# A change to a kernel

A Trainium2 kernel in raw Bass. Each change is traced through the code before it is run; then its result is given, and at the end why.

## The inputs

From the reference program:

~~~python
kernel_name = 'mk_seq_preln_d1_jaxref_r8_1cd66c'
~~~

The reference program's inputs, by name, type and shape:

~~~text
L0_attn_x: float32 [16, 256, 128]
L0_attn_Wq: float32 [8, 128, 128]
L0_attn_bq: float32 [8, 128]
L0_attn_Wk: float32 [8, 128, 128]
L0_attn_bk: float32 [8, 128]
L0_attn_Wv: float32 [8, 128, 128]
L0_attn_bv: float32 [8, 128]
L0_attn_Wo: float32 [8, 128, 128]
L0_attn_bo: float32 [8, 128]
L0_attn_g1: float32 [8, 128]
L0_attn_be1: float32 [8, 128]
L0_attn_g2: float32 [8, 128]
L0_attn_be2: float32 [8, 128]
L0_attn_W1: float32 [8, 128, 512]
L0_attn_c1: float32 [8, 512]
L0_attn_W2: float32 [8, 512, 128]
L0_attn_c2: float32 [8, 128]
L0_attn_gf: float32 [128]
L0_attn_bef: float32 [128]
L0_ffn_gamma: float32 [128]
L0_ffn_beta: float32 [128]
L0_ffn_router_w: float32 [8, 128]
L0_ffn_W1: float32 [8, 128, 512]
L0_ffn_W2: float32 [8, 512, 128]
~~~

## The kernel

This version passes the check below. Parts that the changes do not touch are left out, as marked.

~~~python
from contextlib import ExitStack
import numpy as np
import concourse.bass as bass
from concourse import mybir
F32 = mybir.dt.float32
F32R = mybir.dt.float32r
ALU = mybir.AluOpType
ACT = mybir.ActivationFunctionType
AX = mybir.AxisListType
P = 128
LAYERS = 8
EXPERTS = 8
HEADS, HEAD = 16, 8
FF = 4
HALVES = 8
T = 4
N = T * P
SLOTS = HALVES // 2
# ... lines 19 to 24 left out
KVW = P + HEADS
# ... lines 26 to 40 left out
XW = P + 2
# ... lines 42 to 45 left out
RING, YB, XROW = 8, 22, 4
# ... lines 47 to 54 left out
N_BLOCKS = sum(STAGE)
SECOND_GROUP = FIRST[GROUPS[1][0]]
# ... lines 57 to 62 left out
R_GIN, R_BIN, R_BO = 0, 1, 2
R_G1, R_B1, R_C2 = 3, 4, 5
R_BK = 6
def wait(eng, sem, count):
    if not isinstance(count, int) or count > 0:
        eng.wait_ge(sem, count)
def upto(l, s, h, per=1, base=0):
    return l * (HALVES * per) + per * (2 * s + h + 1 + base)
# ... lines 71 to 96 left out
BLOCK = 32
QUADRANTS = P // BLOCK
def swapped(l, s):
    return l * SLOTS + s >= 0 and MOVED[l * SLOTS + s]
def flipped(l, s):
    return l * SLOTS + s >= 0 and FLIPPED[l * SLOTS + s]
def moves_upto(l, s, h=1):
# ... lines 104 to 109 stand in the diff
        i -= 1
    return flips_upto(i, 1) if i >= 0 else HALVES
def build(nc, x, rows, cols, wqkv, wo, w1, w2, router, out):
    ctx = ExitStack()
    with ctx:
        def sb(name, shape, dt=F32):
            return ctx.enter_context(nc.sbuf_tensor(name, shape, dt))
        def sem(name):
            return ctx.enter_context(nc.semaphore(name))
        psum = ctx.enter_context(nc.psum_tensor("psum", [P, 8, 512], F32))
        def ps(b):
            return psum[:, b, :]
        def pair_tiles(b):
            return psum[:, b:b + 2, :].rearrange("p b (t n) -> p (b t) n", t=2)
# ... lines 124 to 154 left out
        heads = sb("heads", [P, EXPERTS, N])
        qt = [heads[:, h, :] for h in two]
# ... lines 157 to 162 left out
        att = [heads[:, 4 + h, :].rearrange("p (t n) -> p t n", t=T) for h in two]
        att_t = [heads[:, 6 + h, :] for h in two]
        w2_all = heads[:, :, :].rearrange("p e (c n) -> p e c n", c=FF)
        s1 = [sb(f"s1{h}", [P, T, P]) for h in two]
        s2 = [sb(f"s2{h}", [P, T, P]) for h in two]
        x1_hi = [sb(f"x1_hi{h}", [P, N], F32R) for h in two]
        x1_lo = [sb(f"x1_lo{h}", [P, N], F32R) for h in two]
        res_f = [sb(f"res_f{h}", [P, T, P]) for h in two]
        hid = [sb(f"hid{h}", [P, FF, N]) for h in two]
# ... lines 172 to 178 left out
        r_raw = sb("r_raw", [P, EXPERTS])
        r_sc = sb("r_sc", [P, EXPERTS])
        r_bias = sb("r_bias", [P, 2, EXPERTS])
        bef = sb("bef", [P, P])
# ... lines 183 to 195 left out
        xrow = [sb(f"xrow{k}", [P, 2, T, XW]) for k in range(XROW)]
# ... lines 197 to 223 left out
        summed = sb("summed", [1, EXPERTS, EXPERTS])
# ... lines 225 to 248 left out
        end_gin, end_bin, end_g1 = row[:, 0:1, R_BO, :], row[:, 0:1, R_C2, :], row[:, 1:2, R_BO, :]
        spill = nc.dram_tensor("spill", (P, QUADRANTS, 2 * N // QUADRANTS), F32, kind="Internal").ap()
        blocks = xrow[0][:, :, :, :].rearrange("p h t c -> p (h t c)")[:, 0:2 * N]
        def gathered(h):
            return feature[:, :, :].rearrange("p h n -> p (h n)").rearrange(
                "p (q h t i) -> p h t q i", q=QUADRANTS, h=2, t=T)[:, h]
        def in_order(rows):
# ... lines 256 to 261 stand in the diff
            if k < 2 * T:
# ... lines 263 to 266 left out
        def loaded(u, k):
            if k == 0:
                return xt_lo[:, u].bitcast(F32).rearrange("p (t n) -> p t n", t=T)
            return res_a[:, u] if u >= T else hid[u % 2][:, 2 + u // 2].rearrange("p (t n) -> p t n", t=T)
# ... lines 271 to 277 stand in the diff
        const_step, const_done, rows_summed = sem("const_step"), sem("const_done"), sem("rows_summed")
        qkv_scaled, qkv_split = sem("qkv_scaled"), sem("qkv_split")
        w1_scaled, w1_split = sem("w1_scaled"), sem("w1_split")
        gain_done, gain1_done = sem("gain_done"), sem("gain1_done")
        boff_done, bias_mm, bias_done = sem("boff_done"), sem("bias_mm"), sem("bias_done")
        q_mm, kvp_mm, kvm_mm, att_mm, attt_mm = (sem(n) for n in ("q_mm", "kvp_mm", "kvm_mm", "att_mm", "attt_mm"))
        wo_mm, t1_mm, w1_mm, w2_mm, t2_mm = (sem(n) for n in ("wo_mm", "t1_mm", "w1_mm", "w2_mm", "t2_mm"))
        q_rel, q_exp, k_rel, k_exp, attt_sb = (sem(n) for n in ("q_rel", "q_exp", "k_rel", "k_exp", "attt_sb"))
        exp_table, gelu_table = sem("exp_table"), sem("gelu_table")
        turned_done, spilled, swapped_in = sem("turned_done"), sem("spilled"), sem("swapped_in")
        x1_hi_done, hid_done, xt_hi_done = sem("x1_hi_done"), sem("hid_done"), sem("xt_hi_done")
        kt_done, v_done, qt_done, k_done, kv_done = (sem(n) for n in ("kt_done", "v_done", "qt_done", "k_done", "kv_done"))
        den_done, rec_done, att_done = sem("den_done"), sem("rec_done"), sem("att_done")
        s1_done, stat1_done, mv1_done, x1_done, x1_lo_done = (sem(n) for n in ("s1_done", "stat1_done", "mv1_done", "x1_done", "x1_lo_done"))
        s2_done, stat2_done, mv2_done, x2_done, xt_lo_done = (sem(n) for n in ("s2_done", "stat2_done", "mv2_done", "x2_done", "xt_lo_done"))
# ... lines 293 to 300 stand in the diff
        r_prep, rb_mm, rb_done, r_mm, r_sub, r_ex, r_step = (
            sem(n) for n in ("r_prep", "rb_mm", "rb_done", "r_mm", "r_sub", "r_ex", "r_step"))
        member_done, count_done, rank_mm, over_done, slot_done, table_done = (
            sem(n) for n in ("member_done", "count_done", "rank_mm", "over_done", "slot_done", "table_done"))
        filled, w12_all_in, w1_copied = sem("filled"), sem("w12_all_in"), sem("w1_copied")
        sent = [sem(f"sent{k}") for k in range(XROW)]
# ... lines 307 to 314 left out
        LAST = LAYERS - 1
        def times(k, ring, n):
            return (n - k + ring - 1) // ring if n > k else 0
        def flip_bank(u):
# ... lines 319 to 325 stand in the diff
            def load_raw(l):
# ... lines 327 to 336 left out
            def set_wo(l):
                if l < LAST:
                    wait(sp, wo_mm, upto(l, -1, 1))
                sp.dma_start((this_wo if l < LAST else last_wo)[:, :], wo[bass.ds(l, 1)].rearrange("l p n -> (l p) n")
                             ).then_inc(wo_in if l < LAST else last_in, 16)
# ... lines 342 to 345 left out
            def set_w2(l):
                if l < LAST:
                    wait(sp, w2_mm, upto(l, -1, 1))
                sp.dma_start(this_w2[:, :, :] if l < LAST else last_w2,
                             w2[bass.ds(l, 1)].rearrange("l (c p) n -> (l p) c n", p=P)
                             ).then_inc(w2_in if l < LAST else last_in, 16)
            def load_rows(l, ring):
# ... lines 353 to 355 left out
                sp.dma_start(row[:, ring:ring + 1].rearrange("p l r n -> p (l r n)"),
                             rows[bass.ds(l, 1)].rearrange("l n -> (l n)").partition_broadcast(P)).then_inc(row_in, 16)
            sp.dma_start(x_all[:, 0], x[0]).then_inc(x_in[0], 16)
            sp.dma_start(col[:, :], cols).then_inc(col_in, 16)
            load_raw(0)
            sp.dma_start(x_all[:, 1], x[1]).then_inc(x_in[1], 16)
# ... lines 362 to 369 stand in the diff
                    return
                sp.wait_ge(turned_done, moves_upto(l, s))
                if any(MOVED[:l * SLOTS + s]):
                    sp.wait_ge(xt_lo_done, flipped_upto(l, s, 0) - 1)
                sp.dma_start(spill.rearrange("p f c -> p (f c)"), blocks).then_inc(spilled, 16)
                sp.wait_ge(spilled, 16 * (moves_upto(l, s) // 2))
                for f in range(QUADRANTS):
                    sp.dma_start(
# ... lines 378 to 391 stand in the diff
                swap_blocks(l, -2)
                load_rows(l + 1, 1 - ring)
# ... lines 394 to 419 stand in the diff
            sp.dma_start(w1_all, w1_near).then_inc(w12_all_in, 16)
            sp.wait_ge(wo_mm, upto(LAST, 3, 1))
# ... lines 422 to 490 left out
        def _(pool):
# ... lines 492 to 595 left out
            def inv_std2(l, s, h):
                inv_std(2 + h, mv2_done, var2_done, pow2_done, rstd2_done, upto(l, s, h, base=8),
                        x2_done, upto(l, s - 1, h, base=8))
            def rows_of(kind, ring):
                return row[:, ring:ring + 1, kind, :].to_broadcast([P, T, P])
            def sum_rows(l, ring):
                wait(pool, row_in, l * 16 + 16)
                for kind, other in ((R_BIN, R_BO), (R_B1, R_C2)):
                    r = row[:, ring, kind, :]
                    g.tensor_tensor(r, r, row[:, ring, other, :], ALU.add).then_inc(rows_summed, 4)
# ... lines 606 to 615 left out
            def scale_resid(l, s, h):
                u = half_at(l, s, h)
                if final(l, s):
                    pool.wait_ge(last_in, 80)
                r = end_gin.to_broadcast([P, T, P]) if final(l, s) else rows_of(R_GIN, (layer_at(l, s) + 1) % 2)
                wait(pool, x2_done, upto(l, s, h, base=8))
                wait(pool, s1_done, upto(l, s, h))
                g.tensor_tensor(res_a[:, u], s2[h][:, :, :], r, ALU.mult).then_inc(resa_mul, 1)
            def offset_resid(l, s, h):
                u = half_at(l, s, h)
                r = end_bin.to_broadcast([P, T, P]) if final(l, s) else rows_of(R_BIN, (layer_at(l, s) + 1) % 2)
# ... lines 627 to 633 stand in the diff
                g.tensor_scalar(boff[:, :], ones[:, :], col[:, C_BETA:C_BETA + 1], 0.0, ALU.mult, ALU.add).then_inc(r_prep, 1)
            def start(u):
                inv_std(2 + u, mv2_done, var2_done, pow2_done, rstd2_done, u + 1)
            def start_resid(u):
                pool.wait_ge(x2_done, u + 1)
                g.tensor_tensor(res_a[:, u], first_norm(u), rows_of(R_BIN, 0), ALU.add).then_inc(resa_done, 1)
# ... lines 640 to 651 left out
            wait(pool, rows_summed, 8)
            for u in range(HALVES // 2):
# ... lines 654 to 660 stand in the diff
            steps = [0]
# ... lines 662 to 675 left out
            def lo_moved(l, s, h):
                wait(pool, xt_hi_done, flipped_upto(l, s, h))
                wait(pool, xt_lo_done, flipped_upto(l, s, h) - 1)
                u = half_at(l, s, h)
                g.tensor_tensor(in_order(xt_lo[:, u]), gathered(h), in_order(xt_hi[:, u].bitcast(F32)),
                                ALU.subtract).then_inc(xt_lo_done, 1)
            def slot(l, ring, s, first, last):
                p1, p2 = not first or s >= 1, not first or s >= 2
                if p1:
                    inv_std1(l, s - 1, 0)
                    inv_std1(l, s - 1, 1)
                    if first and s == 1:
                        for u in range(HALVES // 2, HALVES):
# ... lines 689 to 699 stand in the diff
                if s == 1:
                    if not last:
# ... lines 702 to 714 left out
                if 1 <= l < 1 + HALVES // SLOTS:
# ... lines 716 to 722 stand in the diff
                    offset_resid(l, s - 2, 0)
                if swapped(l, s - 3):
# ... lines 725 to 734 stand in the diff
# ... lines 735 to 770 left out
        def _(act):
            a = nc.scalar
            def load_table(func, column, loaded, count):
                wait(act, loaded, count)
                a.activation(warm[:, column:column + 1], ones[:, 0:1], func).then_inc(loaded, 1)
# ... lines 776 to 784 left out
            def phi_k(l, s, h):
                wait(act, kt_done, upto(l, s, h))
                wait(act, k_done, upto(l, s - 1, h))
                a.activation(ek[h][:, :, :], kt[h][:, :, :], ACT.Relu, scale=-1.0).then_inc(k_rel, 1)
                wait(act, k_rel, upto(l, s, h))
                a.activation(ek[h][:, :, :], ek[h][:, :, :], ACT.Exp, scale=-1.0).then_inc(k_exp, 1)
# ... lines 791 to 797 stand in the diff
                    wait(act, resa_done, HALVES)
                for c in range(FF):
# ... lines 800 to 806 stand in the diff
                wait(act, wo_mm, upto(l, s - 1, h))
                a.activation(att_t[h][:, :], ps(2 * h), ACT.Copy).then_inc(attt_sb, 1)
            def split_xt(l, s, h):
                wait(act, t2_mm, pe_flips_upto(l, s, h))
                wait(act, kvp_mm, upto(l, s, h))
                a.activation(xt_hi[:, half_at(l, s, h)], ps(4 + h), ACT.Copy).then_inc(xt_hi_done, 1)
# ... lines 813 to 825 left out
            def norm1(l, s, h):
                wait(act, rstd1_done, upto(l, s, h))
                scale_rows(h, s1[h], s1[h], x1_done)
            def norm2(l, s, h):
                wait(act, rstd2_done, upto(l, s, h, base=8))
                scale_rows(2 + h, s2[h], s2[h], x2_done)
# ... lines 832 to 838 left out
            def start(u):
                act.wait_ge(rstd2_done, u + 1)
                scale_rows(2 + u, x_all[:, u], first_norm(u), x2_done)
            def start_split(u):
                wait(act, t2_mm, u + 1)
                a.activation(xt_hi[:, u], ps(START_BANK[u]), ACT.Copy).then_inc(xt_hi_done, 1)
# ... lines 845 to 851 left out
# ... lines 852 to 866 stand in the diff
                if first and s == 0:
# ... lines 868 to 873 left out
                if p1:
                    load_table(ACT.Gelu, 0, gelu_table, l * SLOTS + (s - 1))
                    split_x1(l, s - 1, 1)
# ... lines 877 to 888 stand in the diff
                    norm2(l, s - 2, 1)
                    return
                flips = p2 and flipped(l, s - 2)
                if flips:
                    split_xt(l, s - 2, 0)
                if p2:
                    norm2(l, s - 2, 1)
# ... lines 896 to 907 stand in the diff
                    a.activation(xrow[u % XROW][:, 0, t, 0:P], x_all[:, u, t, :], ACT.Identity,
# ... lines 909 to 997 left out
        def _(dve):
# ... lines 999 to 1017 left out
            def queries(l, s, h):
                wait(dve, q_exp, upto(l, s, h))
                wait(dve, att_mm, upto(l, s - 1, h))
                d.scalar_tensor_tensor(out=qt[h][:, :], in0=ps(3 * h), scalar=bq_one[:, bass.ds(layer_at(l, s), 1)],
                                       in1=eq[h][:, :], op0=ALU.add, op1=ALU.max).then_inc(qt_done, 1)
            def keys(l, s, h):
                wait(dve, k_exp, upto(l, s, h))
                d.scalar_tensor_tensor(out=kt[h][:, :, :], in0=kt[h][:, :, :], scalar=1.0,
                                       in1=ek[h][:, :, :], op0=ALU.add, op1=ALU.max).then_inc(k_done, 1)
            def mask_kv(l, s, h):
                wait(dve, kvm_mm, upto(l, s, h))
                wait(dve, att_mm, upto(l, s - 1, h))
                src = ps(1 + h).rearrange("p (q n) -> p q n", q=2)
                d.tensor_tensor(kv[h][:, :, 0:P], src[:, :, 0:P],
                                mask[:, 0:P].unsqueeze(1).to_broadcast([P, 2, P]), ALU.mult)
                d.tensor_tensor(kv[h][:, :, P:KVW], src[:, :, P:P + 1].to_broadcast([P, 2, HEADS]),
                                mask[:, P:KVW].unsqueeze(1).to_broadcast([P, 2, HEADS]), ALU.mult).then_inc(kv_done, 1)
# ... lines 1035 to 1041 stand in the diff
                wait(dve, rec_done, upto(l, s, h))
                d.tensor_tensor(att[h][:, :, :].rearrange("p t (a c) -> p t a c", c=HEAD),
                                src[:, :, 0:P].rearrange("p t (a c) -> p t a c", c=HEAD),
                                rec[h][:, :, :].unsqueeze(3).to_broadcast([P, T, HEADS, HEAD]), ALU.mult
                                ).then_inc(att_done, 1)
            def add_res1(l, s, h):
# ... lines 1048 to 1052 left out
                d.tensor_tensor(s1[h][:, :, :], ps(7 - h).rearrange("p (t n) -> p t n", t=T), res_a[:, u],
                                ALU.add).then_inc(s1_done, 1)
            def moments1(l, s, h):
                wait(dve, s1_done, upto(l, s, h))
                wait(dve, rstd1_done, upto(l, s - 1, h))
                moments(h, s1[h], stat1_done, mv1_done, upto(l, s, h))
# ... lines 1059 to 1065 stand in the diff
                wait(dve, resf_done, upto(l, s, h))
                if flipped(l, s - 1):
# ... lines 1068 to 1076 left out
            def moments2(l, s, h):
                wait(dve, s2_done, upto(l, s, h))
                wait(dve, rstd2_done, upto(l, s - 1, h, base=8))
                moments(2 + h, s2[h], stat2_done, mv2_done, upto(l, s, h, base=8))
            def low_part(u, b):
                d.tensor_tensor(xt_lo[:, u], ps(b), xt_hi[:, u].bitcast(F32), ALU.subtract).then_inc(xt_lo_done, 1)
            def lo_xt(l, s, h):
                wait(dve, xt_hi_done, flipped_upto(l, s, h))
                wait(dve, xt_lo_done, flipped_upto(l, s, h) - 1)
                low_part(half_at(l, s, h), 4 + h)
            def turn(l, s, h):
# ... lines 1088 to 1097 stand in the diff
                d.tensor_tensor(kvb, b[:, 0:2 * P].rearrange("p (a b) -> p a b", a=2), kvb, ALU.add)
# ... lines 1099 to 1103 left out
            def start(u):
                dve.wait_ge(x_in[u], 16)
                moments(2 + u, x_all[:, u], stat2_done, mv2_done, u + 1)
            def start_lo(u):
                wait(dve, xt_hi_done, u + 1)
                low_part(u, START_BANK[u])
# ... lines 1110 to 1185 left out
            def sum_moments(u):
                dve.wait_ge(outer_done, u + 1)
                half_moments(1, u, x_all, mvg_done)
            def slot(l, ring, s, first, last):
                p1, p2 = not first or s >= 1, not first or s >= 2
                flips = p2 and flipped(l, s - 2)
# ... lines 1192 to 1197 stand in the diff
                queries(l, s, 0)
                keys(l, s, 0)
# ... lines 1200 to 1492 left out
        def _(pe):
            t_ = nc.tensor
            def three(out_, a_hi, a_lo, b_hi, b_lo):
                t_.matmul(out_, a_hi, b_hi, start=True, stop=False)
                t_.matmul(out_, a_hi, b_lo, start=False, stop=False)
                return t_.matmul(out_, a_lo, b_hi, start=False, stop=True)
            def project(l, s, h, first, last):
                u, of = half_at(l, s, h), layer_at(l, s)
                qkv = next_qkv if of == LAST else this_qkv
                if begins_layer(l, s) and h == 0:
                    if first or of == LAST:
                        pe.wait_ge(qkv_split, of * 8 + 8)
# ... lines 1505 to 1517 stand in the diff
                    b = ps((1, 4)[h] + t // 2)[:, (t % 2) * 256:(t % 2) * 256 + 256]
                    tile = slice(t * P, (t + 1) * P)
                    ins = three(b, xt_hi[:, u, tile], xt_lo[:, u, tile], qkv[:, 0, P:QKV], qkv[:, 1, P:QKV])
                ins.then_inc(kvp_mm, 1)
            def key_value(l, s, h):
# ... lines 1523 to 1528 left out
                ins.then_inc(kvm_mm, 1)
# ... lines 1530 to 1541 stand in the diff
                for t in range(T):
                    ins = t_.transpose(ps(b)[:, t * P:(t + 1) * P], src[:, t, :], ident[:, :])
                return ins
            def flips(u):
                pe.wait_ge(outer_done, u + 1)
# ... lines 1547 to 1555 left out
            def flip_att(l, s, h):
                wait(pe, att_done, upto(l, s, h))
                flip(2 * h, att[h]).then_inc(attt_mm, 1)
            def out_proj(l, s, h):
                of = layer_at(l, s)
# ... lines 1561 to 1577 stand in the diff
                if begins_layer(l, s) and h == 0:
                    if of == LAST:
                        pe.wait_ge(w1_split, LAYERS * 8)
                    else:
                        wait(pe, w1_in, of * 16 + 16)
# ... lines 1583 to 1595 stand in the diff
            def ff_down(l, s, h, between=None):
                of = layer_at(l, s)
                down = last_w2 if of == LAST else this_w2
# ... lines 1599 to 1605 stand in the diff
                        ins = t_.matmul(ps(down_bank(l, s, h))[:, t * P:(t + 1) * P], hid[h][:, c, t * P:(t + 1) * P],
# ... lines 1607 to 1610 left out
            def flip_x2(l, s, h):
                wait(pe, x2_done, upto(l, s, h, base=8))
                wait(pe, hid_done, upto(l, s + 1, 1, per=FF) - 3 + h)
                flip(4 + h, s2[h]).then_inc(t2_mm, 1)
            def bias_products(l):
                if isinstance(l, int) and l == 0:
# ... lines 1617 to 1623 stand in the diff
                    ins = t_.matmul(b[:, 260 + c:261 + c], raw_w1[:, c * P:(c + 1) * P], col[:, bass.ds(l + C_B1, 1)],
                                    start=True, stop=True)
                ins.then_inc(bias_mm, 8)
            def router_bias():
                pe.wait_ge(r_prep, 2)
                t_.matmul(ps(1)[:, 0:EXPERTS], boff[:, :], r_raw[:, :], start=True, stop=True)
                t_.matmul(ps(1)[:, EXPERTS:2 * EXPERTS], ones[:, :], r_sc[:, :], start=True, stop=True).then_inc(rb_mm, 1)
            pe.wait_ge(const_done, 1)
            def start(u):
                pe.wait_ge(x2_done, u + 1)
# ... lines 1634 to 1640 stand in the diff
            bias_products(0)
# ... lines 1642 to 1652 stand in the diff
                    flip_x1(l, s - 1, 0)
# ... lines 1654 to 1660 left out
                attention(l, s, 0, first)
# ... lines 1662 to 1689 stand in the diff
                pe.wait_ge(xnt_done, 2 * p + 2)
                wait(pe, over_done, p)
                if p == 0:
                    pe.wait_ge(att_done, upto(LAST, 3, 0))
# ... lines 1694 to 1697 left out
            def rank(p):
# ... lines 1699 to 1704 left out
                for j in range(2 * T):
                    place_of = ps(1)[:, (2 * T + j) * EXPERTS:(2 * T + j + 1) * EXPERTS]
                    last = j == 0 and begins
# ... lines 1708 to 1715 left out
                          counted_bf[p][:, :], start=True, stop=True).then_inc(rank_mm, 1)
# ... lines 1717 to 1723 stand in the diff
# ... lines 1724 to 1726 left out
                if b < 2:
                    pe.wait_ge(hid_done, upto(LAST, 3, 1, per=FF))
# ... lines 1729 to 1778 left out
def kernel(**inputs):
# ... lines 1780 to 1783 left out
    A = "L0_attn_"
# ... lines 1785 to 1787 left out
    rows = np.stack([gin, bin_, np.concatenate([a[A + "bo"], zeros]),
                     np.concatenate([a[A + "g1"], a[A + "gf"][None]]), np.concatenate([a[A + "be1"], a[A + "bef"][None]]),
                     np.concatenate([a[A + "c2"], zeros]), np.concatenate([a[A + "bk"], zeros]),
                     np.concatenate([a[A + "bv"], zeros])], axis=1).reshape(LAYERS + 1, ROWS * P)
# ... lines 1792 to 1811 left out
~~~

## The check

Each version is built for the chip and then run in the instruction-level simulator with its race detector on. The run must end, and the outputs must be finite and agree with the reference within bounds. A version can fail by a data race, a semaphore race, a deadlock, NaN or inf, wrong values, a read of memory that it has not written, or a refusal by the build. The simulator fills memory that was never written with NaN and refuses most reads of bytes that still belong to an earlier tile.

## Change 1, to the kernel above

~~~diff
--- before.py
+++ after.py
@@ -104,6 +104,18 @@
     return 2 * sum(MOVED[:l * SLOTS + s]) + h + 1
 def pe_flips_upto(l, s, h):
     return HALVES + 2 * sum(FLIPPED[:l * SLOTS + s]) + h + 1
+LATE = (LAYERS - 1) * SLOTS + 2
+def turned_late(l, s):
+    return l * SLOTS + s < LATE
+def att_upto(l, s, h):
+    i = l * SLOTS + s
+    return 16 * QUADRANTS * (i + 1) if i < LATE else 16 * QUADRANTS * LATE + 2 * (i - LATE) + h + 1
+def up_bank(l, s, h, c):
+    return ((3, 2, 4, 5), (0, 1, 6, 7))[h][c] if turned_late(l, s + 1) else 3 + h + c
+def x1_bank(l, s, h):
+    return 7 if h == 0 or turned_late(l, s + 1) else 0
+def att_bank(l, s, h):
+    return (4, 0)[h] if turned_late(l, s) else 2 * h
 def banks_upto(l, s):
     i = l * SLOTS + s
     while i >= 0 and not FLIPPED[i]:
@@ -256,6 +268,15 @@
             return rows.rearrange("p (t q i) -> p t q i", t=T, q=QUADRANTS)
         def turned(h):
             return blocks.rearrange("p (f h t i) -> p h t f i", f=QUADRANTS, h=2, t=T)[:, h]
+        att_spill = nc.dram_tensor("att_spill", (P, QUADRANTS, 2 * N // QUADRANTS), F32, kind="Internal").ap()
+        att_blocks = xrow[1][:, :, :, :].rearrange("p h t c -> p (h t c)")[:, 0:2 * N]
+        att_rows = heads[:, 6:8, :].rearrange("p e n -> p (e n)")
+        def att_turned(h):
+            return att_blocks.rearrange("p (f i h t) -> p h t f i", f=QUADRANTS, h=2, t=T)[:, h]
+        def att_tile(l, s, h, k):
+            if not turned_late(l, s):
+                return att_t[h][:, k * P:(k + 1) * P]
+            return att_rows.rearrange("p (n h t) -> p h t n", h=2, t=T)[:, h, k]
         def x_t(k):
             return eq[k][:, 0:P]
         def y_slot(k):
@@ -271,7 +292,7 @@
         def results(u, k):
             return ys[k * TOKENS + u * N:k * TOKENS + u * N + N].rearrange("(t p) n -> p t n", p=P)
         x_in = [sem(f"x_in{u}") for u in range(HALVES)]
-        col_in, row_in, router_in = sem("col_in"), sem("row_in"), sem("router_in")
+        col_in, row_in, late_in = sem("col_in"), sem("row_in"), sem("late_in")
         raw_in, last_in = sem("raw_in"), sem("last_in")
         qkv_in, wo_in, w1_in, w2_in = sem("qkv_in"), sem("wo_in"), sem("w1_in"), sem("w2_in")
         out_done = sem("out_done")
@@ -293,8 +314,8 @@
         var1_done, pow1_done, rstd1_done = sem("var1_done"), sem("pow1_done"), sem("rstd1_done")
         var2_done, pow2_done, rstd2_done = sem("var2_done"), sem("pow2_done"), sem("rstd2_done")
         resf_mul, resf_done, resa_mul, resa_done = (sem(n) for n in ("resf_mul", "resf_done", "resa_mul", "resa_done"))
-        offset_done, mv0_done, std0_done, outer_done, bef_in = (
-            sem(n) for n in ("offset_done", "mv0_done", "std0_done", "outer_done", "bef_in"))
+        offset_done, mv0_done, std0_done, outer_done, att_spilled = (
+            sem(n) for n in ("offset_done", "mv0_done", "std0_done", "outer_done", "att_spilled"))
         p_step, mvg_done, std_done, fin_ready = (sem(n) for n in ("p_step", "mvg_done", "std_done", "fin_ready"))
         xn_done, xrow_done, fin_scaled = sem("xn_done"), sem("xrow_done"), sem("fin_scaled")
         ft_mm, xnt_done = sem("ft_mm"), sem("xnt_done")
@@ -319,7 +340,7 @@
             return 4 + u % 2 if u < 4 else (0, 3)[u % 2]
         START_BANK = (4, 5, 6, 7, 6, 7, 4, 5)
         def down_bank(l, s, h):
-            return 3 if h == 0 else 0 if l == LAST and s == 3 else 6
+            return 3 if h == 0 else 0 if (l == LAST and s == 3) or turned_late(l, s + 2) else 6
         block = ctx.enter_context(nc.Block())
         @block.sync
         def _(sp):
@@ -362,8 +383,8 @@
             load_rows(0, 0)
             for u in range(2, HALVES):
                 sp.dma_start(x_all[:, u], x[u]).then_inc(x_in[u], 16)
-            sp.dma_start(r_raw[:, :], router).then_inc(router_in, 16)
-            sp.dma_start(bef[:, :], rows[LAYERS, R_B1 * P:(R_B1 + 1) * P].partition_broadcast(P)).then_inc(bef_in, 16)
+            sp.dma_start(r_raw[:, :], router).then_inc(late_in, 16)
+            sp.dma_start(bef[:, :], rows[LAYERS, R_B1 * P:(R_B1 + 1) * P].partition_broadcast(P)).then_inc(late_in, 16)
             set_wo(0)
             def swap_blocks(l, s):
                 if not swapped(l, s):
@@ -378,14 +399,32 @@
                         feature[f * BLOCK:(f + 1) * BLOCK].rearrange("p h n -> p (h n)").rearrange(
                             "p (q c) -> p q c", q=QUADRANTS),
                         spill[:, f, :].rearrange("(q j) c -> j q c", q=QUADRANTS)).then_inc(swapped_in, 16)
+            def bounce(l, s):
+                i = l * SLOTS + s
+                sp.wait_ge(attt_mm, upto(l, s, 1))
+                wait(sp, attt_sb, 16 * QUADRANTS * i)
+                sp.dma_start(att_spill.rearrange("p f c -> p (f c)"), att_blocks).then_inc(att_spilled, 16)
+                sp.wait_ge(att_spilled, 16 * i + 16)
+                wait(sp, wo_mm, upto(l, s - 1, 1))
+                for f in range(QUADRANTS):
+                    sp.dma_start(att_rows[f * BLOCK:(f + 1) * BLOCK].rearrange("p (q c) -> p q c", q=QUADRANTS),
+                                 att_spill[:, f, :].rearrange("(q j) c -> j q c", q=QUADRANTS)).then_inc(attt_sb, 16)
             def fill(first):
                 if first == 0:
                     sp.wait_ge(const_done, 1)
                 sp.dma_start(xs.rearrange("(n p) c -> p n c", p=P)[:, bass.ds(first, FILL)],
                              pad[:, :, :].to_broadcast([P, FILL, XW])).then_inc(filled, 16)
+            def load_end_rows():
+                for kind, to, summed in ((R_GIN, end_gin, LAST), (R_BIN, end_bin, LAST), (R_G1, end_g1, LAYERS)):
+                    wait(sp, rows_summed, summed * 8)
+                    sp.dma_start(to, rows[LAYERS:LAYERS + 1, kind * P:(kind + 1) * P].rearrange("l n -> (l n)")
+                                 .partition_broadcast(P).unsqueeze(1)).then_inc(last_in, 16)
             def layer(l, ring):
                 swap_blocks(l, -3)
                 load_raw(l + 1)
+                if l > 0:
+                    set_wo(l)
+                bounce(l, 0)
                 set_w1(l)
                 if l > 0:
                     fill((l - 1) * PIECES * FILL)
@@ -394,26 +433,27 @@
                 set_w2(l)
                 if l > 0:
                     fill(((l - 1) * PIECES + 1) * FILL)
+                bounce(l, 1)
                 swap_blocks(l, -1)
                 if l > 0:
                     fill(((l - 1) * PIECES + 2) * FILL)
+                bounce(l, 2)
                 swap_blocks(l, 0)
                 if l + 1 < LAST:
                     set_qkv(l + 1)
-                set_wo(l + 1)
-            def load_end_rows():
-                for kind, to, summed in ((R_GIN, end_gin, LAST), (R_BIN, end_bin, LAST), (R_G1, end_g1, LAYERS)):
-                    wait(sp, rows_summed, summed * 8)
-                    sp.dma_start(to, rows[LAYERS:LAYERS + 1, kind * P:(kind + 1) * P].rearrange("l n -> (l n)")
-                                 .partition_broadcast(P).unsqueeze(1)).then_inc(last_in, 16)
+                else:
+                    set_wo(LAST)
+                    set_w2(LAST)
+                    load_end_rows()
+                bounce(l, 3)
             layer(0, 0)
             sp.wait_ge(const_done, 1)
             for l in range(1, LAST):
                 layer(l, l % 2)
-            set_w2(LAST)
-            load_end_rows()
             swap_blocks(LAST, -3)
+            bounce(LAST, 0)
             swap_blocks(LAST, -2)
+            bounce(LAST, 1)
             sp.dma_start(w1_near, w1[LAYERS:LAYERS + EXPERTS].rearrange("e p n -> p e n")).then_inc(w12_all_in, 16)
             sp.wait_ge(kvp_mm, upto(LAST, 3, 1))
             sp.wait_ge(w12_all_in, 16)
@@ -627,7 +667,7 @@
                 wait(pool, resa_mul, upto(l, s, h))
                 g.tensor_tensor(res_a[:, u], res_a[:, u], r, ALU.add).then_inc(resa_done, 1)
             def prep_router():
-                pool.wait_ge(router_in, 16)
+                pool.wait_ge(late_in, 32)
                 g.tensor_scalar(r_sc[:, :], r_raw[:, :], col[:, C_GAMMA:C_GAMMA + 1], 0.0, ALU.mult, ALU.add).then_inc(r_prep, 1)
                 wait(pool, bias_mm, LAYERS * 8)
                 wait(pool, boff_done, LAYERS * 8)
@@ -654,7 +694,7 @@
                 start_resid(u)
             def offset_input(u):
                 if u == 0:
-                    pool.wait_ge(bef_in, 16)
+                    pool.wait_ge(late_in, 32)
                 pool.wait_ge(x2_done, u + 1)
                 g.tensor_tensor(x_all[:, u], x_all[:, u], bef[:, :].unsqueeze(1).to_broadcast([P, T, P]),
                                 ALU.add).then_inc(offset_done, 1)
@@ -689,11 +729,12 @@
                             start_resid(u)
                     resid_f(l, s - 1, 0)
                     resid_f(l, s - 1, 1)
-                if p2:
+                late = turned_late(l, s)
+                if p2 and not late:
                     inv_std2(l, s - 2, 0)
-                if swapped(l, s - 3):
+                if swapped(l, s - 3) and not late:
                     lo_moved(l, s - 3, 0)
-                if p2:
+                if p2 and not late:
                     scale_resid(l, s - 2, 0)
                     if last and s == 3:
                         sum_inv(0)
@@ -716,7 +757,19 @@
                     offset_input((l - 1) * SLOTS + s)
                 elif l == 1 + HALVES // SLOTS:
                     router_constants(s)
-                if p2:
+                if s == 1 and not last:
+                    sum_rows(l + 1, 1 - ring)
+                    wait(pool, rows_summed, l * 8 + 16)
+                if late:
+                    if p2:
+                        inv_std2(l, s - 2, 0)
+                        inv_std2(l, s - 2, 1)
+                    if swapped(l, s - 3):
+                        lo_moved(l, s - 3, 0)
+                    if p2:
+                        scale_resid(l, s - 2, 0)
+                        offset_resid(l, s - 2, 0)
+                elif p2:
                     inv_std2(l, s - 2, 1)
                     if last and s == 2:
                         stack_inv(0)
@@ -725,10 +778,7 @@
                     lo_moved(l, s - 3, 1)
                 if p2:
                     resid_a(l, s - 2, 1)
-                if s == 1 and not last:
-                    sum_rows(l + 1, 1 - ring)
-                    wait(pool, rows_summed, l * 8 + 16)
-                elif (s == 2 and l + 1 == LAST) or (s == 3 and l + 1 < LAST):
+                if (s == 2 and l + 1 == LAST) or (s == 3 and l + 1 < LAST):
                     hi_w1(l + 1)
             def scatter(p, i):
                 u, k, t = 2 * p + i // (2 * T), i // T % 2, i % T
@@ -791,7 +841,7 @@
             def split_x1(l, s, h):
                 wait(act, t1_mm, upto(l, s, h))
                 wait(act, w1_mm, upto(l, s - 1, h, per=FF))
-                a.activation(x1_hi[h][:, :], ps(7 if h == 0 else 0), ACT.Copy).then_inc(x1_hi_done, 1)
+                a.activation(x1_hi[h][:, :], ps(x1_bank(l, s, h)), ACT.Copy).then_inc(x1_hi_done, 1)
             def gelu(l, s, h):
                 lw = layer_at(l, s)
                 if l == 0:
@@ -800,7 +850,7 @@
                     if c == 0:
                         wait(act, w2_mm, upto(l, s - 1, h))
                     wait(act, w1_mm, upto(l, s, h, per=FF) - (FF - 1 - c))
-                    a.activation(hid[h][:, c, :], ps(3 + h + c), ACT.Gelu,
+                    a.activation(hid[h][:, c, :], ps(up_bank(l, s, h, c)), ACT.Gelu,
                                  bias=col[:, bass.ds(lw * FF + (C_C1 + c), 1)]).then_inc(hid_done, 1)
             def copy_att(l, s, h):
                 wait(act, attt_mm, upto(l, s, h))
@@ -852,15 +902,21 @@
             start(3)
             def slot(l, s, first, last):
                 p1, p2 = not first or s >= 1, not first or s >= 2
+                late = turned_late(l, s)
                 phi_q(l, s, 0)
                 phi_k(l, s, 0)
-                if p1:
+                if p1 and not late:
                     norm1(l, s - 1, 0)
                 phi_q(l, s, 1)
+                if late:
+                    if p1:
+                        norm1(l, s - 1, 0)
+                    phi_k(l, s, 1)
                 if p1:
                     split_x1(l, s - 1, 0)
                     norm1(l, s - 1, 1)
-                phi_k(l, s, 1)
+                if not late:
+                    phi_k(l, s, 1)
                 if last and s == 3:
                     feature_rows(0)
                     feature_rows(1)
@@ -877,12 +933,24 @@
                     gelu(l, s - 1, 0)
                 if swapped(l, s - 3):
                     split_moved(l, s - 3, 0)
-                if p2:
+                if p2 and not late:
                     norm2(l, s - 2, 0)
                 if p1:
                     gelu(l, s - 1, 1)
                 if swapped(l, s - 3):
                     split_moved(l, s - 3, 1)
+                if late:
+                    load_table(ACT.Exp, 1, exp_table, l * SLOTS + s)
+                    if p2:
+                        norm2(l, s - 2, 0)
+                        norm2(l, s - 2, 1)
+                    if p2 and flipped(l, s - 2):
+                        split_xt(l, s - 2, 0)
+                        split_xt(l, s - 2, 1)
+                    if first and s == 0:
+                        start_split(6)
+                        start_split(7)
+                    return
                 copy_att(l, s, 0)
                 copy_att(l, s, 1)
                 if last and s == 3:
@@ -896,12 +964,11 @@
                 load_table(ACT.Exp, 1, exp_table, l * SLOTS + s)
                 if flips:
                     split_xt(l, s - 2, 1)
-                if first and s == 0:
-                    start_split(6)
-                    start_split(7)
             def token_tiles(u, tiles):
                 p, at = u // 2, (u % 2) * T
                 act.wait_ge(std_done, p + 1)
+                if u == 1:
+                    act.wait_ge(att_spilled, 16 * LATE)
                 if u >= XROW:
                     act.wait_ge(sent[u % XROW], 16 * 2 * T * (u // XROW))
                 for t in tiles:
@@ -1035,7 +1102,7 @@
             def attend(l, s, h):
                 wait(dve, att_mm, upto(l, s, h))
                 wait(dve, attt_mm, upto(l, s - 1, h))
-                src = pair_tiles(2 * h)
+                src = pair_tiles(att_bank(l, s, h))
                 d.tensor_scalar(den[h][:, :, :], src[:, :, P:KVW], DEN_EPS, None, ALU.add).then_inc(den_done, 1)
                 wait(dve, den_done, upto(l, s, h))
                 d.reciprocal(rec[h][:, :, :], den[h][:, :, :]).then_inc(rec_done, 1)
@@ -1059,7 +1126,7 @@
             def lo_x1(l, s, h):
                 wait(dve, x1_hi_done, upto(l, s, h))
                 wait(dve, w1_mm, upto(l, s - 1, h, per=FF))
-                d.tensor_tensor(x1_lo[h][:, :], ps(7 if h == 0 else 0), x1_hi[h][:, :].bitcast(F32),
+                d.tensor_tensor(x1_lo[h][:, :], ps(x1_bank(l, s, h)), x1_hi[h][:, :].bitcast(F32),
                                 ALU.subtract).then_inc(x1_lo_done, 1)
             def add_res2(l, s, h):
                 wait(dve, w2_mm, upto(l, s, h))
@@ -1088,10 +1155,14 @@
                 wait(dve, x2_done, upto(l, s, h, base=8))
                 wait(dve, swapped_in, 16 * QUADRANTS * (moves_upto(l, s) // 2 - 1))
                 d.transpose(turned(h), s2[h][:, :, :].rearrange("p t (f j) -> p t f j", f=QUADRANTS)).then_inc(turned_done, 1)
+            def turn_att(l, s, h):
+                wait(dve, att_done, upto(l, s, h))
+                wait(dve, att_spilled, 16 * (l * SLOTS + s))
+                d.transpose(att_turned(h), att[h][:, :, :].rearrange("p t (f j) -> p t f j", f=QUADRANTS)).then_inc(attt_mm, 1)
             def biases(l, ring):
                 wait(dve, bias_mm, l * 8 + 8)
                 wait(dve, row_in, l * 16 + 16)
-                b = ps(1)
+                b = ps(1 if l == 0 else 6)
                 kvb = row[:, ring, R_BK:R_BK + 2, :]
                 bq = col[:, bass.ds(l + C_BQ, 1)]
                 c1 = col[:, bass.ds(l * FF + C_C1, FF)]
@@ -1192,6 +1263,61 @@
                 turns = p2 and swapped(l, s - 2)
                 if begins_layer(l, s):
                     wait(dve, bias_done, layer_at(l, s) * 8 + 8)
+                if turned_late(l, s):
+                    if p1:
+                        add_res1(l, s - 1, 0)
+                        moments1(l, s - 1, 0)
+                        add_res1(l, s - 1, 1)
+                    keys_values(l, s, 0)
+                    keys_values(l, s, 1)
+                    keys(l, s, 0)
+                    queries(l, s, 0)
+                    if p1:
+                        moments1(l, s - 1, 1)
+                    keys(l, s, 1)
+                    queries(l, s, 1)
+                    if first and s == 0:
+                        start(7)
+                    if p2:
+                        add_res2(l, s - 2, 1)
+                    if p1:
+                        lo_x1(l, s - 1, 0)
+                    if first and s == 0:
+                        start_lo(2)
+                        start_lo(3)
+                    mask_kv(l, s, 0)
+                    mask_kv(l, s, 1)
+                    attend(l, s, 0)
+                    turn_att(l, s, 0)
+                    attend(l, s, 1)
+                    turn_att(l, s, 1)
+                    if p1:
+                        lo_x1(l, s - 1, 1)
+                    if s == 2:
+                        biases(l + 1, 1 - ring)
+                    if p2:
+                        moments2(l, s - 2, 0)
+                        moments2(l, s - 2, 1)
+                    if first and s == 0:
+                        start_lo(4)
+                        start_lo(5)
+                    if turns:
+                        turn(l, s - 2, 0)
+                    if p1:
+                        add_res2(l, s - 1, 0)
+                    if turns:
+                        turn(l, s - 2, 1)
+                    if flips:
+                        lo_xt(l, s - 2, 0)
+                        lo_xt(l, s - 2, 1)
+                    if first and s == 0:
+                        start_lo(6)
+                        start_lo(7)
+                    return
+                if turned_late(l, s - 1):
+                    add_res1(l, s - 1, 0)
+                    moments1(l, s - 1, 0)
+                    add_res1(l, s - 1, 1)
                 keys_values(l, s, 0)
                 if p1:
                     moments1(l, s - 1, 1)
@@ -1505,13 +1631,16 @@
                     else:
                         wait(pe, qkv_in, of * 16)
                 wait(pe, xt_lo_done, input_upto(l, s, h))
+                if h == 0 and turned_late(l, s - 1):
+                    wait(pe, att_done, upto(l, s - 1, 1))
+                    wait(pe, hid_done, upto(l, s - 2, 1, per=FF) - 2)
                 if h == 1:
                     wait(pe, s2_done, upto(l, s - 2, 0))
                 three(ps(3 * h), qkv[:, 0, 0:P], qkv[:, 1, 0:P], xt_hi[:, u], xt_lo[:, u]).then_inc(q_mm, 1)
                 if h == 1:
                     wait(pe, xt_lo_done, (2 if s == 0 else HALVES) if first and s < 3 else banks_upto(l, s - 3))
-                elif h == 0 and ((s == 3 and not last) or (first and s == 0)):
-                    wait(pe, bias_done, l * 8 + (16 if s == 3 else 8))
+                elif h == 0 and first and s == 0:
+                    wait(pe, bias_done, l * 8 + 8)
                 elif h == 0 and s == 3:
                     wait(pe, rb_done, 1)
                 for t in range(T):
@@ -1530,12 +1659,16 @@
             def attention(l, s, h, first):
                 wait(pe, kv_done, upto(l, s, h))
                 wait(pe, qt_done, upto(l, s, h))
-                if h == 0:
+                if turned_late(l, s):
+                    wait(pe, v_done, upto(l, s, 1))
+                    if h == 1:
+                        wait(pe, s2_done, upto(l, s - 2, 1))
+                elif h == 0:
                     wait(pe, x1_lo_done, upto(l, s - 1, 1))
                 else:
                     wait(pe, hid_done, upto(l, s - 1, 0, per=FF) - 3)
                 for t in range(T):
-                    ins = t_.matmul(pair_tiles(2 * h)[:, t, 0:KVW], qt[h][:, t * P:(t + 1) * P],
+                    ins = t_.matmul(pair_tiles(att_bank(l, s, h))[:, t, 0:KVW], qt[h][:, t * P:(t + 1) * P],
                                     kv[h][:, t // 2, :], start=True, stop=True)
                 ins.then_inc(att_mm, 1)
             def flip(b, src):
@@ -1561,17 +1694,22 @@
                 o = last_wo if of == LAST else this_wo
                 if begins_layer(l, s) and h == 0:
                     pe.wait_ge(last_in if of == LAST else wo_in, 80 if of == LAST else of * 16 + 16)
-                wait(pe, attt_sb, upto(l, s, h))
+                wait(pe, attt_sb, att_upto(l, s, h))
                 wait(pe, hid_done, upto(l, s - 1, 1, per=FF) - h)
+                if l == 0 and s == 0:
+                    pe.wait_ge(xt_lo_done, 6)
                 for t in range(T):
-                    ins = t_.matmul(ps(7 - h)[:, t * P:(t + 1) * P], att_t[h][:, t * P:(t + 1) * P], o[:, :],
+                    ins = t_.matmul(ps(7 - h)[:, t * P:(t + 1) * P], att_tile(l, s, h, t), o[:, :],
                                     start=True, stop=True)
                 ins.then_inc(wo_mm, 1)
             def flip_x1(l, s, h, tail=False):
                 wait(pe, x1_done, upto(l, s, h))
-                if h == 1 and not tail:
+                if turned_late(l, s + 1):
+                    if h == 1:
+                        wait(pe, x1_lo_done, upto(l, s, 0))
+                elif h == 1 and not tail:
                     wait(pe, qt_done, upto(l, s + 1, 0))
-                flip(7 if h == 0 else 0, s1[h]).then_inc(t1_mm, 1)
+                flip(x1_bank(l, s, h), s1[h]).then_inc(t1_mm, 1)
             def ff_up(l, s, h, between=None):
                 of = layer_at(l, s)
                 up = next_w1 if of == LAST else this_w1
@@ -1583,13 +1721,20 @@
                 wait(pe, x1_lo_done, upto(l, s, h))
                 for c in range(FF):
                     chunk = slice(c * P, (c + 1) * P)
-                    if h == 0 and c == 3:
+                    if turned_late(l, s + 1):
+                        if h == 0 and c == 2:
+                            wait(pe, att_done, upto(l, s + 1, 0))
+                        elif h == 1 and c == 0:
+                            wait(pe, att_done, upto(l, s + 1, 1))
+                        elif h == 1 and c == 2 and s == 1:
+                            wait(pe, bias_done, l * 8 + 16)
+                    elif h == 0 and c == 3:
                         wait(pe, s2_done, upto(l, s - 1, 1))
-                    if h == 1 and c < 3:
+                    elif h == 1 and c < 3:
                         wait(pe, hid_done, upto(l, s, 0, per=FF) - 2 + c)
                     if l == LAST and s == 2 and h == 0 and 1 <= c < 3:
                         pe.wait_ge(xnt_done, c)
-                    three(ps(3 + h + c), up[:, 0, chunk], up[:, 1, chunk], x1_hi[h][:, :], x1_lo[h][:, :]
+                    three(ps(up_bank(l, s, h, c)), up[:, 0, chunk], up[:, 1, chunk], x1_hi[h][:, :], x1_lo[h][:, :]
                           ).then_inc(w1_mm, 1)
                     if c == 1 and between is not None:
                         between()
@@ -1599,7 +1744,9 @@
                 if begins_layer(l, s) and h == 0:
                     pe.wait_ge(last_in if of == LAST else w2_in, 80 if of == LAST else of * 16 + 16)
                 wait(pe, hid_done, upto(l, s, h, per=FF))
-                if h == 1:
+                if h == 1 and turned_late(l, s + 2):
+                    wait(pe, qt_done, upto(l, s + 2, 0))
+                elif h == 1:
                     wait(pe, s1_done, upto(l, s, 1) if l == LAST and s == 3 else upto(l, s + 1, 1))
                 for t in range(T):
                     for c in range(FF):
@@ -1617,7 +1764,9 @@
                     pe.wait_ge(col_in, 16)
                 wait(pe, raw_in, l * 32 + 32)
                 wait(pe, boff_done, l * 8 + 8)
-                b = ps(1)
+                b = ps(1 if l == 0 else 6)
+                if l > 0:
+                    wait(pe, s1_done, upto(l - 1, 1, 1))
                 t_.matmul(b[:, 0:2 * P], boff[:, :], raw_qkv[:, P:QKV], start=True, stop=True)
                 t_.matmul(b[:, 256:257], raw_qkv[:, 0:P], col[:, bass.ds(l + C_BIN, 1)], start=True, stop=True)
                 for c in range(FF):
@@ -1634,7 +1783,7 @@
                 if 4 <= u < 6:
                     pe.wait_ge(xt_lo_done, u - 1)
                 elif u >= 6:
-                    pe.wait_ge(v_done, 2)
+                    pe.wait_ge(att_done, 1)
                 flip(START_BANK[u], first_norm(u)).then_inc(t2_mm, 1)
             start(0)
             start(1)
@@ -1642,11 +1791,46 @@
             def slot(l, s, first, last):
                 p1, p2 = not first or s >= 1, not first or s >= 2
                 flips2 = p2 and flipped(l, s - 2)
+                if turned_late(l, s):
+                    if p1:
+                        out_proj(l, s - 1, 0)
+                        out_proj(l, s - 1, 1)
+                    project(l, s, 0, first, last)
+                    project(l, s, 1, first, last)
+                    if first and s == 0:
+                        start(2)
+                        start(3)
+                    if p2:
+                        ff_down(l, s - 2, 1)
+                    if p1:
+                        flip_x1(l, s - 1, 0)
+                    if s == 2:
+                        bias_products(l + 1)
+                    key_value(l, s, 0)
+                    key_value(l, s, 1)
+                    attention(l, s, 0, first)
+                    attention(l, s, 1, first)
+                    if p1:
+                        flip_x1(l, s - 1, 1)
+                        ff_up(l, s - 1, 0)
+                        ff_up(l, s - 1, 1)
+                    if first and s == 0:
+                        start(4)
+                        start(5)
+                    if p1:
+                        ff_down(l, s - 1, 0)
+                    if first and s == 0:
+                        start(6)
+                        start(7)
+                    if flips2:
+                        flip_x2(l, s - 2, 0)
+                        flip_x2(l, s - 2, 1)
+                    return
                 project(l, s, 0, first, last)
+                if turned_late(l, s - 1):
+                    out_proj(l, s - 1, 0)
+                    out_proj(l, s - 1, 1)
                 project(l, s, 1, first, last)
-                if first and s == 0:
-                    start(2)
-                    start(3)
                 if p2:
                     ff_down(l, s - 2, 1, between=lambda: flip_x1(l, s - 1, 0))
                 elif p1:
@@ -1662,28 +1846,18 @@
                 attention(l, s, 1, first)
                 if p1:
                     ff_up(l, s - 1, 1)
-                if first and s == 0:
-                    start(4)
-                    start(5)
                 flip_att(l, s, 0)
                 if flips2:
                     flip_x2(l, s - 2, 0)
                 flip_att(l, s, 1)
-                if s == 2 and not last:
-                    bias_products(l + 1)
                 if s == 2 and last:
                     router_bias()
                 if last and s == 3:
                     router_product(0)
                 if p1:
                     ff_down(l, s - 1, 0)
-                if first and s == 0:
-                    pe.wait_ge(xt_lo_done, 6)
                 out_proj(l, s, 0)
                 out_proj(l, s, 1)
-                if first and s == 0:
-                    start(6)
-                    start(7)
                 if flips2:
                     flip_x2(l, s - 2, 1)
             def router_product(p):
@@ -1717,7 +1891,7 @@
             def flip_block(b):
                 pe.wait_ge(block_in[b % RING], 16 * (b // RING + 1) + 16 * times(b % RING, RING, min(b + 1, COPIED)))
                 if b == 0:
-                    pe.wait_ge(attt_sb, upto(LAST, 3, 1))
+                    pe.wait_ge(attt_sb, att_upto(LAST, 3, 1))
                 wait(pe, x_t_done, b)
                 t_.transpose(ps(2)[:, 0:P], xblk[b % RING][:, 0:P], ident[:, :]).then_inc(xf_mm, 1)
             def block_up(b):
~~~

### Trace

1. The diff, in order.
 - Helpers: `LATE = 30`; slots with index `l*SLOTS+s < 30` are "late". Bank choosers are `up_bank`, `x1_bank`, `att_bank`; the count helper is `att_upto`.
 - Build: DRAM `att_spill`; `att_blocks` over `xrow[1]`; `att_rows` over `heads[6:8]`; `att_turned`, `att_tile`.
 - Semaphores: `router_in` and `bef_in` merge into `late_in`; `att_spilled` is new.
 - SP: `bounce` per slot; `set_wo`, `set_w2` and `load_end_rows` move.
 - Pool: slot order; `sum_rows` moves earlier.
 - ACT: late slots return before `copy_att`; `token_tiles` gains a wait.
 - DVE: `turn_att`, and a late slot body.
 - PE: waits, banks, and a late slot body without `flip_att`.

2. Merged semaphore. Two DMAs each add 16 to `late_in`, and both consumers wait for 32. An intermediate value proves nothing, but 32 is the full sum, so the count closes. `bef` and `r_raw` are each read only after 32.

3. Layout of the turned attention. Is `att_tile` what `out_proj` needs? `att_turned(h)` views columns as (f i h t), f=4, i=32, h=2, t=4: 4·32·8 = 1024 = 2N. A 32x32 block transpose of input (p=(q,i), t, f, j) gives partition (q,j) and column (f,i,h,t) holding att[q·32+i, t, f·32+j]. The spill is row (q j), f, c=(i h t). The reload for feature block f writes partitions f·32+j, columns (q,c), from `(q j) c -> j q c`. So partition f·32+j, column q·256+i·8+h·4+t holds att[token q·32+i, t, feature f·32+j]. `att_rows` as (n h t) has n=q·32+i. That is the transpose. `att_rows` is 1024 wide over heads 6 and 7, so the shapes agree.

4. `bounce` counts. At slot i: wait `attt_mm` at `upto(l,s,1)=2i+2`, from two `turn_att`. The wait `attt_sb >= 64i` covers the reads of `att_spill` by the earlier reload before overwrite. `att_spilled` reaches 16i+16. Four reloads add 64, so `att_upto` = 64(i+1). At i=30, `copy_att` adds 1 each: 64·30+1 and +2, matching `2*(i-LATE)+h+1`. `copy_att` waits `attt_mm` at `upto`, now 61 and 62 from `flip_att`, and late slots supplied 60. The reload overwrites heads 6:8 after `wo_mm` of slot i-1. The four reloads of one slot share `attt_sb`, but only full totals are waited.

5. `att_blocks` reuse. `turn_att` waits `att_spilled >= 16i`, so the previous spill has read it. Both halves have that wait. `xrow[1]` is later written by `token_tiles`, which waits `att_spilled >= 480` for u == 1. Other prior users of `xrow[1]`? `blocks` is `xrow[0]` only; other lines are left out.

6. `attend` still has `wait(dve, attt_mm, upto(l, s - 1, h))`, guarding att reuse by the PE flip. Now `attt_mm` is raised by DVE. `turn_att(l,s,0)` raises 2i+1, `turn_att(l,s,1)` 2i+2: monotone, one engine. `flip_att` at i=30 on PE waits `att_done` 61, which follows DVE's wait on `attt_mm`>=59 in `attend(30,0)`; `attend(30,1)` waits 60. The 61st increment needs `att_done` 61, and the explicit wait on DVE before that is for 59 only. Is turn 60 surely counted? SP's `bounce(LAST,1)` waits 60, and PE's `out_proj(29)` waits `attt_sb` 1920 before flip. Since `turned_late(30-1)` puts `out_proj(l,s-1)` inside slot 30 ahead of `flip_att`, this closes.

7. SP order and deadlock. In `layer(l)`: `swap_blocks(-3)`, `load_raw(l+1)`, `set_wo(l)`, `bounce(l,0)`. `set_wo(l)` waits `wo_mm >= upto(l,-1,1) = 8l`; the last layer-(l-1) `out_proj` is in PE slot (l,0), which needs `bounce(l-1,3)`, already issued. It then precedes `out_proj(l,0)` in slot (l,1). `load_raw(l+1)` waits are partly left out. It feeds `bias_products(l+1)` in slot 2, so waits on layer l's split would predate `bounce(l,0)`. `set_w2(l)` before `bounce(l,1)` waits `w2_mm >= 8l`: `ff_down(l-1,3,1)` comes from PE slot (l,1), after `ff_down(l-1,3,0)` in slot (l,0). In slot (l,1) order it precedes `attention(l,1)`, and needs `out_proj(l,0)` from `bounce(l,0)`. Available. `set_w1(l)` needs `w1_mm` of (l-1,3), in slot (l,0). It closes.

8. The tail of layer 6: `set_wo(LAST)`, `set_w2(LAST)`, `load_end_rows()` stand before `bounce(6,3)`. `set_wo(LAST)` skips its `wo_mm` wait and `set_w2(LAST)` has none. `load_end_rows` waits `rows_summed` at 56 for the first two and 64 for `end_g1`. `sum_rows(7)` runs at l=6, s=1 on Pool and adds 4+4, giving 8·8=64. `bounce(6,3)` follows PE/DVE slot (6,3), and Pool slot (6,1) needs only earlier work and `load_rows(7)`, issued earlier in `layer(6)`. No cycle. Destination `end_gin = row[:, 0:1, R_BO]`: ring 0 was layer 6's, and R_BO there is consumed by its `sum_rows`. `end_g1` in ring 1 R_BO waits 64. `last_wo` and `last_w2` placement is left out; their former issue points, after `bounce`-less layer 6, had no stronger wait than program order.

9. PSUM in late slots, PE order: `out_proj` (banks 7,6), `project` h=0 (q 0; kv 1,2), h=1 (q 3; kv 4,5), `ff_down(s-2,1)` bank `down_bank` = 0, `flip_x1(s-1,0)` bank 7, `key_value` into `ps(1+h)`, attention banks 4,5 and 0,1, `flip_x1(.,1)` bank 7, `ff_up` 3,2,4,5 then 0,1,6,7, `ff_down(.,0)` bank 3, `flip_x2` banks 4,5.
 - `ff_down` h=1 on bank 0 waits `qt_done` of (s,0), so q has been read.
 - Attention h=0 on 4,5 waits `v_done(s,1)`: K and V of h=1 read. Attention h=1 on 0,1 waits `s2_done(s-2,1)` for bank 0; bank 1 held `key_value` h=0, and `kv_done(s,1)` follows `kv_done(s,0)` on DVE.
 - `ff_up` h=0: bank 3 needs `qt_done(s,1)`, waited in `attention` h=1. Bank 2 needs `kv_done(s,1)`, same place. Banks 4,5 wait `att_done(s,0)`. h=1 banks 0,1 wait `att_done(s,1)`. Bank 6 was read by `add_res1(s-1,1)`, before `s1_done`, which precedes `x1_done`. Bank 7 was read by `lo_x1(.,1)`, waited through `x1_lo_done`.
 - `ff_down(s-1,0)` bank 3 waits `hid_done` for all of h=0.
 - `flip_x2` on 4,5 waits `hid_done(s-1,1)-3+h`, all of h=0 gelu read.

10. Next slot's reuse: `out_proj(s-1)` on 7,6 waits `hid_done(l,s-2,1) - h`: `upto` for h=0 covers bank 7, and minus 1 covers bank 6. `project` h=0 on 0,1,2: bank 0 and 1 gelu are in that wait; bank 2 earlier. h=1 on bank 3 waits `s2_done(s-2,0)`; banks 4,5 wait `banks_upto(l,s-3)`, the `lo_xt` of the latest flip. When nothing is flipped recently, banks 4,5 last held `ff_up` h=0, covered by `hid_done`.

11. Biases in bank 6: `bias_products(l+1)` in slot 2 waits `s1_done(l,1,1)` because `upto(l-1,...)` takes the argument l+1. That is `add_res1(l,1,1)`, the reader of bank 6. `ff_up(l,1,1)` c=2 waits `bias_done` at 8l+16. `biases(l+1)` needs `row_in` (l+1)·16+16, issued by SP before `bounce(l,1)`, and `bias_mm`. DVE's `biases` stands after `lo_x1(l,1,1)` in slot 2; `lo_x1(l,1,1)` needs PE's `flip_x1` and ACT's split. PE stands at `ff_up` h=1 c=2 by then. No cycle.
 `biases` writes `kvb` and C columns; `sum_rows` on Pool, only within s == 1, now precedes `inv_std2`, `scale_resid` and `offset_resid`.

12. DVE against PE across a late slot: `add_res1(s-1,0)` leads, `out_proj` leads. `turn_att` precedes `lo_x1(s-1,1)`; bounce then runs while `ff_up` goes. `add_res2(s-2,1)` needs `ff_down(s-2,1)` on PE, after `project`, and that needs `qt_done(s,0)`, earlier on DVE. `lo_x1(.,0)` needs `flip_x1(.,0)` after that; ACT order is phi_q1, norm1, phi_k1, split. PE `flip_x1` h=1 waits `x1_lo_done(.,0)` after `attention`; DVE gives it earlier. `moments1(.,1)` needs `rstd1` from Pool on earlier data. `phi_k` h=0 waits `kt_done` from `keys_values`. No cycle.

13. Pool late order: `inv_std2(s-2,0)` and `(s-2,1)`, then `lo_moved(s-3,0)`, `scale_resid`, `offset_resid`. `scale_resid` waits `x2_done` from ACT `norm2(s-2,0)`, at slot end. `lo_moved` needs `split_moved` on ACT, earlier than `norm2`. But next-slot `project` waits `xt_lo_done` from `lo_moved(s-3)`; it serves slots later. `add_res1` of the next slot waits `resa_done` only at a count reached before this slot's residuals. `inv_std2` also waits `x2_done` at the previous slot, satisfied.

14. Start part: slot (0,0) `start(2..7)` on PE against DVE `start_lo`. `start(4)` u=4 bank 6 waits `xt_lo_done` 3; bank 6 last held START u=2, so 3 suffices. u=5 waits 4. u>=6 use banks 4,5 and wait `att_done` 1, then u=7 bank 5: `att_done` 1 covers both banks 4 and 5 as h=0. ACT `start_split(4,5)` placement is in unprinted lines. `out_proj(0,0)` waits `xt_lo_done` 6, so banks 6,7 are read. In slot (0,1) `project` h=1 waits HALVES for 4,5 unless s is 0. Closes.

15. Boundary slot 30: DVE runs `add_res1(29)` first, PE `project` h=0, `out_proj(29)`. `project` h=0 waits `att_done(29,1)` and `hid_done(28,1)-2`, i.e. c=0 and 1 on banks 0,1, while bank 2 fell earlier. `x1_bank(29,1)` is 0 as slot 30 is not late, and `up_bank(29)` is the old one. `down_bank(28,1)` at s+2=30 gives 6, with the old wait `s1_done(29,1)`. The reading by `add_res1(29,1)` of bank 6, which `out_proj(29,1)` writes, is then over. `flip_x1` h=1 on bank 0 waits `qt_done(30,0)`. Closes.

16. Weighing. DVE `transpose` writes into `att_turned` with a strided output and 4-dim input of fp32, the same operand form as `turn`, one element stride 8 instead of contiguous; the Trainium skill states 32×32 blocks without a stride limit. The riskiest new access is the reload into `heads[6:8]`, closed by `wait(sp, wo_mm, upto(l, s - 1, 1))` and by `att_upto`. Residual risk lies in unprinted placements. The forecast is that the run ends with right values.

Verdict before the run: it passes the check (chance of passing: 70 in 100).

### Result

The version deadlocked.

~~~text
DeadlockException: Deadlock detected!
simulate(): machine quiescent with 33 timeline(s) still parked — deadlock:
  core 0 I-110: parked on SemWait { wait: SyncWait { sync_type: semaphore, id: 131, ant_name: Some("kvp_mm"), wait_mode: sem_ge_imm, wait_value: Some(8), wait_reg: None }, receive_overhead_ns: 0 }
  core 0 I-14747: parked on SemWait { wait: SyncWait { sync_type: semaphore, id: 197, ant_name: Some("rb_done"), wait_mode: sem_ge_imm, wait_value: Some(1), wait_reg: None }, receive_overhead_ns: 29 }
  core 0 I-3137: parked on SemWait { wait: SyncWait { sync_type: semaphore, id: 163, ant_name: Some("mv1_done"), wait_mode: sem_ge_imm, wait_value: Some(6), wait_reg: None }, receive_overhead_ns: 35 }
~~~

## Trying a fix

The message shows a wait for `rb_done` at 1, which only `project` prints on PE. The change narrowed the branch before it from `(s == 3 and not last) or (first and s == 0)` to `first and s == 0`. Slot 3 of layer 0 therefore falls into `elif h == 0 and s == 3:`. Its `rb_done` depends on `router_bias()`, which PE issues only in slot 2 of the last layer, so PE waits on its own later work. `kvp_mm` stays at 6: the wait for 8 is `upto(0, 3, 1)`, likely in SP's `set_qkv(1)`. DVE stops in `keys_values(0, 3, 0)` before `moments1(0, 2, 1)`, so `mv1_done` misses 6. The router wait must apply only when `last`. The old `bias_done` wait is not needed there: `bias_products` moved to bank 6, and `ff_up` waits for its reader.

~~~diff
--- before.py
+++ after.py
@@ -1642,5 +1642,5 @@
                 elif h == 0 and first and s == 0:
                     wait(pe, bias_done, l * 8 + 8)
-                elif h == 0 and s == 3:
+                elif h == 0 and s == 3 and last:
                     wait(pe, rb_done, 1)
                 for t in range(T):
~~~

Slot 3 of layers 0 to 6 no longer waits for the router, while slot 3 of the last layer still protects bank 1 after `router_bias()`. Bank 1 in the other layers then has the same guards as in slots 1 and 2, and bank 6 keeps the `bias_done` wait in `ff_up`. The run previously stopped in layer 0, so a later deadlock or race, at the reloads or at slot 30, may have been hidden; the recounted orders close. Chance of passing: 68 in 100.

The patched version passed the check.

The passing run confirms that limiting the `rb_done` wait to `last` lets every layer finish, and that the old `bias_done` wait was not missed. The patched version was not run on a chip. The patch cures the fault, adds no order, and gives up no part of the change. That the wait for `kvp_mm` stands in `set_qkv(1)`, and that DVE stops in `keys_values`, rest on left-out lines.

## Why change 1 failed

The rule comes from the code: PE must not wait for an increment that depends on its own later instruction. Before the change, the arm with `(s == 3 and not last)` stood ahead of the router's arm and kept every layer but the last out of it.

A chip would hang too (not run): the Trainium skill's TensorE page says that only LDWEIGHTS is pulled ahead and matmuls stay in order.

The trace in hindsight. Steps 10 and 14 read only the `h == 1` arm of that chain, and no step visited its `elif` arms. Step 1 reduced the `project` hunk to "PE: waits". Step 9 gave "`project` h=0 (q 0; kv 1,2)" its banks only, and step 7 concluded "It closes" and step 12 "No cycle" without the waits inside `project`.

The hunk prints both sides: `-                elif h == 0 and ((s == 3 and not last) or (first and s == 0)):` became `elif h == 0 and first and s == 0:`, above the unchanged `elif h == 0 and s == 3:`. Evaluating the chain at l=0, s=3, h=0 and looking up where `router_bias()` is issued settles it. Step 16 put the residual risk in "unprinted placements" and forecast that the run ends, but the deciding lines are printed.

Step 11 traced `bias_done` at its new place, `ff_up`, but not what the removed wait's condition had also shielded. Step 8 rested `last_wo` and `last_w2` on the earlier program order, which proves nothing about their new place, although the patched version passed with it.

To carry over. When a change narrows one arm of an `if`/`elif` chain that chooses waits, evaluate the chain for every slot the arm used to catch. Check that the wait it now falls into is raised by something issued before that point on the same engine, or by work that does not depend on what that engine issues later.
